# A change to a kernel

A Trainium2 kernel in raw Bass. Each change is traced through the code before it is run; then its result is given, and at the end why.

## The inputs

The reference program's inputs, by name, type and shape:

~~~text
x: float32 [32, 64, 1024]
itok_B_0_7: int32 [32]
L0_cond_W: float32 [1024, 1024]
L0_cond_Wr: float32 [8, 1024]
L0_cond_A: float32 [8, 16, 1024]
L0_cond_B: float32 [8, 1024, 16]
L0_ffn_W: float32 [1024, 1024]
L0_ffn_b: float32 [1024]
L0_ffn_A: float32 [4, 8, 1024]
L0_ffn_Bm: float32 [4, 1024, 8]
L0_ffn_Wr: float32 [4, 1024]
~~~

## The kernel

This version passes the check below. Parts that the changes do not touch are left out, as marked.

~~~python
import concourse.bass as bass
from concourse import mybir
from contextlib import ExitStack
def adaln_ffn_kernel(nc, part_2, part_1, part_3, part_4, tokens, gate_proj, mix_rows, language, out):
    F32 = mybir.dt.float32
    F32R = mybir.dt.float32r
    I32 = mybir.dt.int32
    U32 = mybir.dt.uint32
    ALU = mybir.AluOpType
    ACT = mybir.ActivationFunctionType
    AX = mybir.AxisListType
    P = 128
    BANK = 512
    D = out.shape[1]
    KC = D // P
    HALF = KC // 2
    TILES = out.shape[0] // P
    PAIRS = TILES // 2
    E1 = 8
    ER1 = gate_proj.shape[2] - E1
    R1 = ER1 // E1
    E2 = 4
    MIX = mix_rows.shape[0]
    ER2 = (MIX - 2) // 3
    R2 = ER2 // E2
    SMALL2 = E2 + ER2
    LANG_BIAS = 5.0
    HB = part_4.shape[2]
    HZ = D // 2
    HSEC = HB - HZ
    ROWS_A = HALF * P
    MCOLS = 2 * HB
    WIDE = 354
    HTAIL = HB - WIDE
    ZT = HZ - WIDE
    GH = (ER1 + E1) // 2
    NARROW = GH + HTAIL
    GATE_AT = WIDE - GH
    SEC_AT = GH + ZT
    STORED = 3 * P
    CUT = (0, 2 * P, HB)
    WARM_UP = 8
    STEPS_F = 7 * HALF
    RING = 6
    Q_P2, Q_P1, Q_P5, Q_P3, Q_P6, Q_P7, Q_P4 = range(7)
    C22, C11, C12, C21 = range(4)
    B11, B22, B21 = range(3)
    T1, T2, T3, T4 = range(4)
    S2, S1, S3, S4 = range(4)
    S_MADE = {S2: 2, S1: 2, S3: 3, S4: 4}
    S_NO_FIRST = {S2: 1, S1: 2, S3: 3, S4: 4}
    S_NO = {S2: 1, S3: 2, S1: 3, S4: 4}
    BANK_A, BANK_B, BANK_C, BANK_D, BANK_T, BANK_U, BANK_WARM = 3, 0, 1, 2, 4, 7, 7
    BANK_NA, BANK_NB, BANK_NC = 6, 7, 4
    FIRST_BANK = (0, 0, 1, 1)
    SECOND_BANK = (2, 3, 6, 7)
    RT_BANK = 4
    ctx = ExitStack()
    with ctx:
        def sb(name, shape, dt=F32):
            return ctx.enter_context(nc.sbuf_tensor(name, shape, dt))
        def sem(name):
            return ctx.enter_context(nc.semaphore(name))
        c0_high = sb("c0_high", [P, 2, HB], F32R)
        c0_low = sb("c0_low", [P, 2, HB], F32R)
        ct_high = sb("ct_high", [P, KC, 2, NARROW], F32R)
        ct_low = sb("ct_low", [P, KC, 2, NARROW], F32R)
        mix = sb("mix", [MIX, D], F32R)
        with nc.sbuf_tensor("c_plain", [P, 4, HALF, HB], F32) as c_plain:
            pass
        t_narrow = sb("t_narrow", [P, 4, HALF, HB], F32R)
        mix_is_low = sb("mix_is_low", [P, 1])
        mix_sign = sb("mix_sign", [P, 1])
        ident = sb("ident", [P, P])
        lang_i = sb("lang_i", [P, TILES], I32)
        lang_f = sb("lang_f", [P, TILES])
        expert_no = sb("expert_no", [P, E1])
        lang_bias = sb("lang_bias", [P, TILES, E1])
        logits = sb("logits", [P, 2, E1])
        top = sb("top", [P, 2, E1])
# ... lines 81 to 93 left out
        vt = sb("vt", [MIX, 2, P], F32R)
        rows = sb("rows", [P, 2, D])
        with nc.sbuf_tensor("bt_high", [P, KC, P], F32R) as bt_high, \
                nc.sbuf_tensor("bt_low", [P, KC, P], F32R) as bt_low:
            pass
        stage = sb("stage", [P, 2, D])
        IN_W = ROWS_A + P + HB
        with nc.sbuf_tensor("in_1", [P, HALF, IN_W], F32) as in_1, \
                nc.sbuf_tensor("in_2", [P, HALF, IN_W], F32) as in_2, \
                nc.sbuf_tensor("in_3", [P, HALF, 2 * ROWS_A + HB], F32) as in_3, \
                nc.sbuf_tensor("in_4", [P, HALF, HB], F32) as in_4, \
                nc.sbuf_tensor("a_sum", [P, HALF, ROWS_A], F32) as a_sum, \
                nc.sbuf_tensor("a_high", [P, RING, ROWS_A], F32R) as a_high, \
                nc.sbuf_tensor("a_low", [P, RING, ROWS_A], F32R) as a_low, \
                nc.sbuf_tensor("b_high", [P, RING, HB], F32R) as b_high, \
                nc.sbuf_tensor("b_low", [P, RING, HB], F32R) as b_low:
# ... lines 110 to 114 left out
        def block_pair(n, name, highs, lows):
            highs[n] = sb(name + "_high", [P, HALF, WIDE], F32R)
            lows[n] = sb(name + "_low", [P, HALF, WIDE], F32R)
        block_pair(B22, "c22", cw_high, cw_low)
        block_pair(T2, "t2", t_high, t_low)
# ... lines 120 to 125 left out
        vt_plain = sb("vt_plain", [ER2, 2, P])
        sb("unused", [P, HALF * (2 * IN_W + 2 * ROWS_A + HB) - 4 * KC * P - 6 * HALF * WIDE - 4 * HALF * P
                      - 2 * (ER1 + P + ER2 + 2 * HSEC + P)])
        block_pair(B11, "c11", cw_high, cw_low)
# ... lines 130 to 135 left out
        sums = ctx.enter_context(nc.psum_tensor("sums", [P, 8, BANK], F32))
# ... lines 137 to 149 left out
        A_OF = {Q_P2: a12, Q_P1: a11, Q_P5: s1, Q_P3: s4, Q_P6: s2, Q_P7: s3, Q_P4: a22}
        B_OF = {Q_P2: b21, Q_P1: b11, Q_P5: t1, Q_P3: b22, Q_P6: t2, Q_P7: t3, Q_P4: t4}
        LOW_RANK = {Q_P2: HALF, Q_P1: 0, Q_P5: 0, Q_P3: HALF}
# ... lines 153 to 162 left out
        TN_ORDER = (T1, T3, T2, T4)
# ... lines 164 to 174 left out
        mask_made = sem("mask_made")
        expert_made = sem("expert_made")
        first_high = sem("first_high")
        first_b_high = sem("first_b_high")
# ... lines 179 to 257 left out
        p7_done = sem("p7_done")
        r1_read = sem("r1_read")
        u2_read = sem("u2_read")
        u3_read = sem("u3_read")
        r22_read = sem("r22_read")
        top_ready = sem("top_ready")
        pair_exp_ready = sem("pair_exp_ready")
        u_ready = sem("u_ready")
        u_turned = sem("u_turned")
        u_half_turned = sem("u_half_turned")
        ut_half_high = sem("ut_half_high")
        ut_high_ready = sem("ut_high_ready")
        ut_low_ready = sem("ut_low_ready")
        y_small_ready = sem("y_small_ready")
        neg_max_ready = sem("neg_max_ready")
        y_exp_ready = sem("y_exp_ready")
        v_turned = sem("v_turned")
        v_rounded = sem("v_rounded")
        vt_ready = sem("vt_ready")
        tails_done = sem("tails_done")
        a_done = sem("a_done")
        b_done = sem("b_done")
        c_done = sem("c_done")
        d_done = sem("d_done")
        tails_out = sem("tails_out")
        a_out = sem("a_out")
        b_out = sem("b_out")
        c_out = sem("c_out")
        d_out = sem("d_out")
        stored = [sem("stored_0"), sem("stored_1")]
        stored_a = sem("stored_a")
        ones_made = sem("ones_made")
        s_first = stage[:, :, :].rearrange("p t (h k c) -> p (t h) k c", h=2, c=P)
        def as_f32(t):
            return t.bitcast(F32)
        def bank(n, a=0, b=WIDE):
            return sums[:, n, a:b]
        def narrow_bank(n):
            return sums[:, n, 0:NARROW]
        def tails(a, b):
            return sums[:, BANK_T:BANK_T + 2, 0:2 * NARROW].rearrange("p t (h c) -> p t h c", h=2)[:, :, :, a:b]
        def tail_of_tile(t, a, b):
            return sums[:, BANK_T + t, 0:2 * NARROW].rearrange("p (h c) -> p h c", h=2)[:, :, a:b]
        def z_of(t, a, b):
            return t.rearrange("p (h c) -> p h c", h=2)[:, :, a:b]
        rows_tail = rows[:, :, :].rearrange("p t (h c) -> p t h c", h=2)[:, :, :, WIDE:HZ]
        def wide_at(h):
            return slice(h * HZ, h * HZ + WIDE)
        def row_tile(dt):
            at = (dt + 2) % HALF * P
            return slice(at, at + P)
        def of_step(n):
            return n // HALF, n % HALF
        def row_sums(dt, p, a=0, b=None):
            b = CUT[p + 1] - CUT[p] if b is None else b
            if p == 0:
                return sums[:, FIRST_BANK[dt], dt % 2 * CUT[1] + a:dt % 2 * CUT[1] + b]
            return sums[:, SECOND_BANK[dt], a:b]
        def rt_sums(p, a=0, b=None):
            b = CUT[p + 1] - CUT[p] if b is None else b
            return sums[:, RT_BANK + p, a:b]
        def two_tiles(lower, p):
            if p == 0:
                return sums[:, FIRST_BANK[2 * lower], :].rearrange("p (t c) -> p t c", t=2)
            n = SECOND_BANK[2 * lower]
            return sums[:, n:n + 2, 0:HB - CUT[1]]
        def two_rows(c, lower, p):
            return c_plain[:, c, 2 * lower:2 * lower + 2, CUT[p]:CUT[p + 1]]
        def wide_of(c):
            return c_plain[:, c, :, 0:WIDE]
        def tail_of(c):
            return c_plain[:, c, :, WIDE:HB]
        def tail_part(t, c):
            h = HALF if c in (C21, C22) else 0
            return t[:, h:h + HALF, 1 if c in (C12, C22) else 0, GH:NARROW]
        def narrow_of(c):
            return c_plain[:, c, :, GATE_AT:HB]
        def ut_plain_at(partitions, c, n):
            h, c = divmod(c, P // 2)
            return narrow[partitions, :, h, c:c + n]
        def ut_plain_half(h):
            return narrow[:, :, h, 0:P // 2]
        def half_of(t, h):
            return t[:, :, h * P // 2:(h + 1) * P // 2]
        def stored_at(h):
            return slice(h * HZ, h * HZ + STORED)
        def sync_program(sp):
            sp.dma_start(in_2[:, 0, 2 * P:ROWS_A], part_2[0, :, 2 * P:ROWS_A]).then_inc(here_2_first[0], 16)
# ... lines 346 to 357 left out
            for odd in range(2):
                sp.dma_start(rows[:, odd, :], tokens[odd]).then_inc(x_here[odd], 16)
            def load_pair(j):
                sp.wait_ge(s_made, 4 * j)
                for odd in range(2):
                    sp.wait_ge(x_split[odd], j)
                    sp.dma_start(stage[:, odd, :], tokens[2 * j + odd]).then_inc(x_here[odd], 16)
            def store(j):
                sp.wait_ge(tails_out, j + 1)
                sp.wait_ge(a_out, j + 1)
                sp.wait_ge(c_out, j + 1)
                sp.dma_start(out[bass.ds(2 * j * P, P), :], rows[:, 0, :]).then_inc(stored[0], 16)
                sp.wait_ge(b_out, j + 1)
                sp.wait_ge(d_out, j + 1)
                sp.dma_start(out[bass.ds((2 * j + 1) * P, P), :], rows[:, 1, :]).then_inc(stored[1], 16)
            def store_last(j):
                def block_out(t, h):
                    at = stored_at(h)
                    return sp.dma_start(out[(2 * j + t) * P:(2 * j + t + 1) * P, at], rows[:, t, at])
                def tail_out(t):
                    return sp.dma_start(z_of(out[(2 * j + t) * P:(2 * j + t + 1) * P, :], STORED, HZ),
                                        z_of(rows[:, t, :], STORED, HZ))
                sp.wait_ge(tails_out, j + 1)
                tail_out(0).then_inc(stored[0], 16)
                tail_out(1).then_inc(stored[1], 16)
                sp.wait_ge(d_out, j + 1)
                block_out(1, 1).then_inc(stored[1], 16)
                sp.wait_ge(b_out, j + 1)
                block_out(1, 0).then_inc(stored[1], 16)
                sp.wait_ge(c_out, j + 1)
                block_out(0, 1).then_inc(stored[0], 16)
            sp.wait_ge(s_split, 4)
            load_pair(1)
            sp.wait_ge(cw_split, 3)
            sp.wait_ge(t_split, 4)
            for c in (C11, C12, C22, C21):
                k = HALF if c in (C21, C22) else 0
                a = GH if c in (C12, C22) else 0
                sp.dma_start(c_plain[:, c, :, GATE_AT:WIDE], gate_proj[:, k:k + HALF, a:a + GH])\
                    .then_inc(gate_again, 16)
            with sp.Fori(0, PAIRS - 2) as j:
                load_pair(j + 2)
                store(j)
            store(PAIRS - 2)
            store_last(PAIRS - 1)
        def gpsimd_program(pool):
            nc.gpsimd.memset(ident[:, :], 0.0).then_inc(ident_made, 1)
            pool.wait_ge(ident_made, 1)
            nc.gpsimd.affine_select(out=ident[:, :], in_=ident[:, :], compare_op=ALU.not_equal, fill=1.0,
                                    base=0, pattern=[[-1, P]], channel_multiplier=1).then_inc(ident_made, 1)
            nc.gpsimd.iota(expert_no[:, :], pattern=[[1, E1]], base=0, channel_multiplier=0,
                           allow_small_or_imprecise_dtypes=True).then_inc(expert_made, 1)
            nc.gpsimd.memset(mix_is_low[:, :], 0.0).then_inc(mask_made, 1)
            pool.wait_ge(mask_made, 1)
            nc.gpsimd.memset(mix_is_low[2 * ER2:3 * ER2, :], 1.0).then_inc(mask_made, 1)
            pool.wait_ge(mask_made, 2)
            nc.gpsimd.affine_select(out=mix_is_low[:, :], in_=mix_is_low[:, :], compare_op=ALU.not_equal, fill=1.0,
                                    base=-(MIX - 1), pattern=[[0, 1]], channel_multiplier=1).then_inc(mask_made, 1)
            pool.wait_ge(mask_made, 3)
            nc.gpsimd.tensor_scalar(mix_sign[:, :], mix_is_low[:, :], -2.0, 1.0, ALU.mult, ALU.add)\
                .then_inc(mask_made, 1)
            pool.wait_ge(lang_here, 16)
            nc.gpsimd.tensor_copy(lang_f[:, :], lang_i[:, :]).then_inc(lang_made, 1)
# ... lines 421 to 423 left out
        def scalar_program(act):
# ... lines 425 to 428 left out
            def copy(out_, in_):
                return nc.scalar.activation(out_, in_, ACT.Copy)
# ... lines 431 to 437 left out
            def round_step(n):
# ... lines 439 to 441 left out
                if q == Q_P2:
                    act.wait_ge(here_2[k], 16)
                elif q == Q_P1:
                    act.wait_ge(here_1[k], 16)
                elif q == Q_P5:
                    act.wait_ge(f_s1, k + 1)
                    act.wait_ge(f_t1, k + 1)
                elif q == Q_P3:
                    act.wait_ge(f_s4, k + 1)
                    act.wait_ge(here_4[k], 16)
                elif q == Q_P6:
                    act.wait_ge(f_s2, k + 1)
                    act.wait_ge(f_t2, k + 1)
                elif q == Q_P7:
                    act.wait_ge(f_s3, k + 1)
                    act.wait_ge(f_t3, k + 1)
                else:
                    act.wait_ge(f_t4, k + 1)
                ins = copy(a_high[:, n % RING, :], A_OF[q][:, k, :])
# ... lines 461 to 467 left out
            def copy_out(q, c):
                for lower in range(2):
                    act.wait_ge(lower_done if lower else upper_done, q + 1)
                    for p in range(2):
                        copy(two_rows(c, lower, p), two_tiles(lower, p)).then_inc(copied_out, 1)
            def round_x(j, odd, x=stage):
                act.wait_ge(x_here[odd], 16 * j + 16)
                copy(st_high[:, odd, :, :].rearrange("p k c -> p (k c)"), x[:, odd, :]).then_inc(x_rounded[odd], 1)
            def round_s(j, n, plain=s_plain):
                act.wait_ge(s_made, 4 * j + S_MADE[n])
                copy(s_high[:, n, :, :], plain[:, n, :, :]).then_inc(s_rounded, 1)
            def round_tail(c):
                copy(tail_part(ct_high, c), tail_of(c)).then_inc(ct_rounded, 1)
            def round_block(n, c):
                copy(cw_high[n][:, :, :], wide_of(c)).then_inc(cw_rounded, 1)
            def round_t(n, c):
                copy(t_high[n][:, :, :], wide_of(c)).then_inc(t_rounded, 1)
# ... lines 485 to 517 left out
            round_step(20)
            round_x(0, 0, rows)
            round_x(0, 1, rows)
            for n in range(21, 23):
                round_step(n)
# ... lines 523 to 548 left out
            def round_tn(n, made):
                act.wait_ge(made, 1)
                copy(tn_high[n], narrow_of(C12 if n == T3 else C11)).then_inc(tn_rounded, 1)
            def round_next(j, n, done):
                act.wait_ge(done, j)
                round_s(j, n)
            def pair(j, first=False, second=False, last=False):
# ... lines 556 to 563 left out
                if steady:
                    act.wait_ge(tails_out, j)
                    act.wait_ge(p1n_done, j - 1)
                    copy(narrow[:, 1, 0, :], narrow_bank(BANK_NA)).then_inc(r1n_read, 1)
# ... lines 568 to 574 left out
                if not first:
                    act.wait_ge(stored[1], 16 * j)
                act.wait_ge(p1_done, j + 1)
                copy(rows[:, 1, wide_at(0)], bank(BANK_A)).then_inc(r1_read, 1)
                if first:
                    act.wait_ge(t4_made, 1)
# ... lines 581 to 590 left out
                if steady and not last:
                    copy(half_of(ut_high, 1), ut_plain_half(1)).then_inc(ut_high_ready, 1)
                else:
                    copy(ut_high[:, :, :], ut_psum).then_inc(ut_high_ready, 1)
                if second:
                    round_tn(T4, t4n_made)
                    round_next(j + 1, S2, p6_done)
                act.wait_ge(neg_max_ready, j + 1)
                for t in range(2):
                    ins = nc.scalar.activation(y_exp[:, t, :], sec[:, t, 0:E2], ACT.Exp,
                                               bias=neg_max[:, t:t + 1], accum_out=y_sum[:, t:t + 1])
                ins.then_inc(y_exp_ready, 1)
                if not steady:
                    act.wait_ge(p2_done, j + 1)
                    round_x(j + 1, 0)
                act.wait_ge(v_turned, j + 1)
                copy(vt[2 * ER2:3 * ER2, :, :], vt_plain[0:ER2, :, :])
                copy(vt[0:ER2, :, :], vt_plain[0:ER2, :, :]).then_inc(v_rounded, 1)
                if not first and not last:
                    round_next(j + 1, S3, p7_done)
                if not steady:
                    if not first:
                        act.wait_ge(stored[0], 16 * j)
                    act.wait_ge(tails_done, j + 1)
                    copy(rows_tail, tails(GH, SEC_AT)).then_inc(tails_out, 1)
                if not last:
                    act.wait_ge(p4_done, j + 1)
                    round_x(j + 1, 1)
                if not first:
                    act.wait_ge(stored[0], 16 * j)
                act.wait_ge(a_done, j + 1)
                copy(rows[:, 0, wide_at(0)], bank(BANK_A)).then_inc(a_out, 1)
                if first:
                    round_next(j + 1, S2, p6_done)
                    round_next(j + 1, S3, p7_done)
                if not last:
                    round_next(j + 1, S1, p5_done)
            pair(0, first=True)
            pair(1, second=True)
            with act.Fori(2, PAIRS - 1) as j:
                pair(j)
            pair(PAIRS - 1, last=True)
            act.wait_ge(a_out, PAIRS)
            act.wait_ge(tails_out, PAIRS)
            act.dma_start(out[(TILES - 2) * P:(TILES - 1) * P, stored_at(0)], rows[:, 0, stored_at(0)])\
                .then_inc(stored_a, 16)
        def vector_program(dve):
            dve.wait_ge(ident_made, 2)
            nc.vector.tensor_scalar(vt[3 * ER2:MIX, :, :], ident[3 * ER2:MIX, :].unsqueeze(1).to_broadcast([2, 2, P]),
                                    0.0, 1.0, ALU.mult, ALU.add).then_inc(ones_made, 1)
            def low_part(dst, src, high):
                return nc.vector.tensor_tensor(dst, src, as_f32(high), ALU.subtract)
            def minus(dst, a, b):
                return nc.vector.tensor_tensor(dst, a, b, ALU.subtract)
            dve.wait_ge(here_2_first[1], 16)
            nc.vector.tensor_copy(b_high[:, 0, 0:CUT[1]], b21[:, 0, 0:CUT[1]]).then_inc(first_b_high, 1)
            dve.wait_ge(first_high, 1)
            low_part(a_low[:, 0, 2 * P:ROWS_A], a12[:, 0, 2 * P:ROWS_A], a_high[:, 0, 2 * P:ROWS_A])\
                .then_inc(first_low, 1)
            dve.wait_ge(first_b_high, 1)
            low_part(b_low[:, 0, 0:CUT[1]], b21[:, 0, 0:CUT[1]], b_high[:, 0, 0:CUT[1]]).then_inc(first_low, 1)
            dve.wait_ge(first_high, 2)
            low_part(a_low[:, 0, 0:2 * P], a12[:, 0, 0:2 * P], a_high[:, 0, 0:2 * P]).then_inc(first_low, 1)
            dve.wait_ge(first_high, 3)
            low_part(b_low[:, 0, CUT[1]:HB], b21[:, 0, CUT[1]:HB], b_high[:, 0, CUT[1]:HB]).then_inc(first_low, 1)
            dve.wait_ge(first_high, 4)
            low_part(bt_low[:, HALF, :], low_rank_in[Q_P2][:, 0, :], bt_high[:, HALF, :]).then_inc(op_split, 1)
            def split_step(n):
                q, k = of_step(n)
                dve.wait_ge(op_a_high, n)
                low_part(a_low[:, n % RING, :], A_OF[q][:, k, :], a_high[:, n % RING, :])
                if q in (Q_P2, Q_P1):
                    c = LOW_RANK[q] + k
                    low_part(bt_low[:, c, :], low_rank_in[q][:, k, :], bt_high[:, c, :])
                dve.wait_ge(op_b_high, n - 1)
                low_part(b_low[:, n % RING, :], B_OF[q][:, k, :], b_high[:, n % RING, :]).then_inc(op_split, 1)
            def add_identity(c):
                at = c * HALF * HB
                diagonal = c_plain[:, :, :, :].rearrange("p b k c -> p (b k c)")[:, at:at + HALF * (HB + P)]
                diagonal = diagonal.rearrange("p (k c) -> p k c", c=HB + P)[:, :, 0:P]
                return nc.vector.tensor_tensor(diagonal, diagonal, ident[:, :].unsqueeze(1).to_broadcast([P, HALF, P]),
                                               ALU.add)
            def make_s1_t1(k):
                dve.wait_ge(here_3[k], 16)
                nc.vector.tensor_tensor(s1[:, k, :], a21[:, k, :], a22[:, k, :], ALU.add).then_inc(f_s1, 1)
                minus(t1[:, k, :], b12[:, k, :], b11[:, k, :]).then_inc(f_t1, 1)
            def make_s2(k):
                dve.wait_ge(f_s1, k + 1)
                minus(s2[:, k, :], s1[:, k, :], a11[:, k, :]).then_inc(f_s2, 1)
            def make_s4(k, n=1):
                dve.wait_ge(f_s2, k + n)
                minus(s4[:, k:k + n, :], a12[:, k:k + n, :], s2[:, k:k + n, :]).then_inc(f_s4, n)
            def make_t2(k, n=1):
                for i in range(k, k + n):
                    dve.wait_ge(here_4[i], 16)
                dve.wait_ge(f_t1, k + n)
                minus(t2[:, k:k + n, :], b22[:, k:k + n, :], t1[:, k:k + n, :]).then_inc(f_t2, n)
            def make_s3():
                dve.wait_ge(f_s1, HALF)
                minus(s3, a11, a21).then_inc(f_s3, HALF)
            def make_t3():
                dve.wait_ge(f_t1, HALF)
                minus(t3, b22, b12).then_inc(f_t3, HALF)
            def make_t4():
                dve.wait_ge(f_t2, HALF)
                minus(t4, b21, t2).then_inc(f_t4, HALF)
            def add_out(q, c, lower, onto):
                if lower:
                    dve.wait_ge(stepped, (q + 1) * HALF)
                else:
                    dve.wait_ge(upper_done, q + 1)
                for p in range(2):
                    nc.vector.tensor_tensor(two_rows(c, lower, p), two_tiles(lower, p), two_rows(onto, lower, p),
                                            ALU.add).then_inc(added_out, 1)
            def split_x(j, odd, x=stage):
                dve.wait_ge(x_rounded[odd], j + 1)
                low_part(st_low[:, odd, :, :].rearrange("p k c -> p (k c)"), x[:, odd, :],
                         st_high[:, odd, :, :].rearrange("p k c -> p (k c)")).then_inc(x_split[odd], 1)
            def split_s(j, n, plain=s_plain, no=S_NO):
                dve.wait_ge(s_rounded, 4 * j + no[n])
                low_part(s_low[:, n, :, :], plain[:, n, :, :], s_high[:, n, :, :]).then_inc(s_split, 1)
            TAIL_ORDER = (C11, C12, C22, C21)
            def add_s(j, n, plain, x=stage):
                def block_of(odd, h):
                    return x[:, odd, h * HALF * P:(h + 1) * HALF * P]
                def s_of(n):
                    return plain[:, n, :, :].rearrange("p k c -> p (k c)")
                if n == S1:
# ... lines 719 to 722 left out
                    nc.vector.tensor_tensor(s_of(S1), block_of(1, 0), block_of(1, 1), ALU.add).then_inc(s1_made, 1)
                elif n == S2:
                    dve.wait_ge(s1_made, j + 1)
                    minus(s_of(S2), s_of(S1), block_of(0, 0)).then_inc(s_made, 2)
                elif n == S3:
                    minus(s_of(S3), block_of(0, 0), block_of(1, 0)).then_inc(s_made, 1)
                else:
                    dve.wait_ge(s_made, 4 * j + 2)
                    minus(s_of(S4), block_of(0, 1), s_of(S2)).then_inc(s_made, 1)
            MADE = (S1, S2, S3, S4)
            def split_tail(c):
                dve.wait_ge(ct_rounded, TAIL_ORDER.index(c) + 1)
                low_part(tail_part(ct_low, c), tail_of(c), tail_part(ct_high, c)).then_inc(ct_split, 1)
            def split_block(n, c):
                dve.wait_ge(cw_rounded, n + 1)
                low_part(cw_low[n][:, :, :], wide_of(c), cw_high[n][:, :, :]).then_inc(cw_split, 1)
            def split_t(n, c):
                dve.wait_ge(t_rounded, n + 1)
                low_part(t_low[n][:, :, :], wide_of(c), t_high[n][:, :, :]).then_inc(t_split, 1)
            def make_t(dst, a, b, made):
                minus(wide_of(dst), wide_of(a), wide_of(b)).then_inc(made, 1)
# ... lines 744 to 765 left out
            make_t2(0)
            dve.wait_ge(rt_read, 1)
            dve.wait_ge(stepped, (Q_P1 + 1) * HALF)
            nc.vector.tensor_tensor(c0_sum[:, 0:CUT[1]], rt_sums(0), c0_sum[:, 0:CUT[1]], ALU.add).then_inc(c0_added, 1)
            nc.vector.tensor_tensor(c0_sum[:, CUT[1]:HB], rt_sums(1), c0_sum[:, CUT[1]:HB], ALU.add)\
                .then_inc(c0_added, 1)
            make_t2(1)
            dve.wait_ge(c0_rounded, 1)
            low_part(c0_low[:, 0, :], c0_sum, c0_high[:, 0, :]).then_inc(c0_split, 1)
            split_step(12)
            make_t2(2, 2)
            split_step(13)
            make_s3()
            dve.wait_ge(gate_high, 1)
            low_part(ct_low[:, :, :, 0:GH], gate_in.rearrange("p (k h c) -> p k h c", k=KC, h=2),
                     ct_high[:, :, :, 0:GH]).then_inc(gate_split, 1)
            split_step(14)
            dve.wait_ge(copied_out, 4 * (Q_P1 + 1))
            nc.vector.tensor_tensor(c_plain[:, C11, :, :], c_plain[:, C11, :, :], c_plain[:, C21, :, :], ALU.add)\
                .then_inc(c11_made, 1)
            dve.wait_ge(c11_made, 1)
            add_identity(C11).then_inc(c11_made, 1)
            dve.wait_ge(mix_high, 1)
            dve.wait_ge(mask_made, 4)
            nc.vector.tensor_scalar(mix_in, mix_in, mix_is_low[0:MIX, 0:1], None, ALU.mult).then_inc(mix_masked, 1)
            dve.wait_ge(mix_masked, 1)
            nc.vector.scalar_tensor_tensor(out=mix[:, :], in0=as_f32(mix[:, :]), scalar=mix_sign[0:MIX, 0:1],
                                           in1=mix_in, op0=ALU.mult, op1=ALU.add).then_inc(mix_split, 1)
            split_step(15)
            make_t3()
            dve.wait_ge(lang_made, 1)
            dve.wait_ge(expert_made, 1)
            nc.vector.tensor_tensor(lang_bias[:, :, :], lang_f[:, :].unsqueeze(2).to_broadcast([P, TILES, E1]),
                                    expert_no[:, :].unsqueeze(1).to_broadcast([P, TILES, E1]),
                                    ALU.is_equal).then_inc(lang_matched, 1)
            split_tail(C11)
            split_step(16)
            make_t4()
            for n in range(17, 20):
                split_step(n)
            dve.wait_ge(copied_out, 4 * (Q_P5 + 1))
            add_identity(C22).then_inc(ident_added, 1)
            dve.wait_ge(stepped, (Q_P3 + 1) * HALF)
            for n in MADE:
                add_s(0, n, s_first, rows)
            dve.wait_ge(c0_rounded, 2)
            low_part(c0_low[:, 1, 0:CUT[1]], rt_sums(0), c0_high[:, 1, 0:CUT[1]])
            low_part(c0_low[:, 1, CUT[1]:HB], rt_sums(1), c0_high[:, 1, CUT[1]:HB]).then_inc(c0_split, 1)
            split_step(20)
            split_x(0, 0, rows)
            split_x(0, 1, rows)
            split_step(21)
            split_step(22)
            dve.wait_ge(copied_out, 4 * (Q_P3 + 1))
            add_out(Q_P6, C12, 0, C12)
            add_out(Q_P6, C12, 1, C12)
            split_step(23)
            split_block(B11, C11)
            dve.wait_ge(added_out, 4)
            make_t(C11, C12, C11, t1_made)
            split_step(24)
            split_step(25)
            split_tail(C12)
# ... lines 829 to 849 left out
            def make_tn(dst, a, b, made):
                minus(narrow_of(dst), narrow_of(a), narrow_of(b)).then_inc(made, 1)
            def split_tn(n):
                dve.wait_ge(tn_rounded, TN_ORDER.index(n) + 1)
                low_part(tn_low[n], narrow_of(C12 if n == T3 else C11), tn_high[n]).then_inc(tn_split, 1)
            def add_sums(dst, n, onto):
                return nc.vector.tensor_tensor(dst, n, onto, ALU.add)
            STEPS = 10
            BLOCK = 32
            def turn_u(j):
                dve.wait_ge(u_ready, j + 1)
                for h in range(2):
                    for q in range(h * P // BLOCK // 2, (h + 1) * P // BLOCK // 2):
                        rows_at = slice(q * BLOCK, (q + 1) * BLOCK)
                        for i in range(P // BLOCK):
                            at = slice(i * BLOCK, (i + 1) * BLOCK)
                            ins = nc.vector.transpose(ut_plain_at(at, q * BLOCK, BLOCK), u[rows_at, :, at])
                    ins.then_inc((u_half_turned, u_turned)[h], 1)
            def pair(j, first=False, second=False, last=False):
# ... lines 869 to 872 left out
                def link(ins):
                    step[0] += 1
                    ins.then_inc(vec, 1)
                    dve.wait_ge(vec, base + step[0])
                def next_s(n):
                    if not last:
                        add_s(j + 1, n, s_plain)
# ... lines 880 to 894 left out
                if steady:
# ... lines 896 to 912 left out
                    gate_logits = narrow[:, :, :, GH - E1 // 2:GH]
                else:
                    dve.wait_ge(narrow_ready, j + 1)
                    gate_logits = tails(GH - E1 // 2, GH)
# ... lines 917 to 941 left out
                HE = E1 // 2
                for t in range(2):
                    proj = narrow[:, t, :, 0:HE * R1] if steady else tail_of_tile(t, 0, HE * R1)
                    ins = nc.vector.scalar_tensor_tensor(
                        out=u[:, t, :].rearrange("p (h e r) -> p h e r", h=2, e=HE),
# ... lines 947 to 954 left out
                def add_u3():
                    if not first:
                        dve.wait_ge(stored[1], 16 * j)
                    dve.wait_ge(p7_done, j + 1)
                    add_sums(rows[:, 1, wide_at(1)], bank(BANK_B), rows[:, 1, wide_at(0)]).then_inc(u3_read, 1)
                def add_r22():
                    dve.wait_ge(u3_read, j + 1)
                    dve.wait_ge(p5_done, j + 1)
                    add_sums(rows[:, 1, wide_at(1)], bank(BANK_C), rows[:, 1, wide_at(1)]).then_inc(r22_read, 1)
                if not first:
                    dve.wait_ge(stored[0], 16 * j)
                dve.wait_ge(r1_read, j + 1)
                dve.wait_ge(p6_done, j + 1)
                add_sums(rows[:, 0, wide_at(1)], bank(BANK_B), rows[:, 1, wide_at(0)]).then_inc(u2_read, 1)
                if turning:
                    turn_u(j)
# ... lines 971 to 973 left out
                if turning:
                    low_part(half_of(ut_low, 1), ut_plain_half(1), half_of(ut_high, 1)).then_inc(ut_low_ready, 1)
                else:
                    low_part(ut_low[:, :, :], ut_psum, ut_high[:, :, :]).then_inc(ut_low_ready, 1)
                if turning:
# ... lines 979 to 992 left out
                if steady:
                    link(add_sums(sec_halves, tails(SEC_AT, NARROW), narrow[:, :, :, SEC_AT:NARROW]))
                else:
                    link(nc.vector.tensor_copy(sec_halves, tails(SEC_AT, NARROW)))
                nc.vector.tensor_reduce(neg_max[:, :], sec[:, :, 0:E2], AX.X, ALU.max,
# ... lines 998 to 1024 left out
                if second:
                    split_tn(T4)
                if not last:
                    split_x(j + 1, 0)
                if first:
                    next_s(S1)
                    next_s(S2)
                if second:
                    split_s(j + 1, S2)
                if steady:
                    dve.wait_ge(tails_done, j + 1)
                    add_sums(rows_tail, tails(GH, SEC_AT), narrow[:, :, :, GH:SEC_AT]).then_inc(tails_out, 1)
                if second:
                    split_s(j + 1, S3)
                if first:
                    next_s(S3)
                    next_s(S4)
                dve.wait_ge(r22_read, j + 1)
                dve.wait_ge(d_done, j + 1)
                add_sums(rows[:, 1, wide_at(1)], bank(BANK_D), rows[:, 1, wide_at(1)]).then_inc(d_out, 1)
                dve.wait_ge(b_done, j + 1)
                add_sums(rows[:, 1, wide_at(0)], bank(BANK_B), rows[:, 1, wide_at(0)]).then_inc(b_out, 1)
                if turning:
                    split_s(j + 1, S3)
                if not last:
                    split_x(j + 1, 1)
                if first:
                    split_s(j + 1, S2)
                    split_s(j + 1, S3)
                dve.wait_ge(c_done, j + 1)
                add_sums(rows[:, 0, wide_at(1)], bank(BANK_C), rows[:, 0, wide_at(1)]).then_inc(c_out, 1)
                assert step[0] == STEPS, step
            pair(0, first=True)
            pair(1, second=True)
            with dve.Fori(2, PAIRS - 1) as j:
                pair(j)
            pair(PAIRS - 1, last=True)
        def tensor_program(pe):
            def mm(out_, lhs, rhs, start=False, stop=False):
                return nc.tensor.matmul(out_, lhs, rhs, start=start, stop=stop, skip_group_check=True)
            def pe_loop(start, end):
                return nc.Fori(start, end, engines=(mybir.EngineType.PE,), hint_back_edge=True)
            HH, HL, LH = range(3)
            ones = nc.const_aps.tensor(1.0, [P, BANK], mybir.dt.bfloat16)
            for n in range(WARM_UP):
                w = BANK if n < WARM_UP - 1 else BANK // 2
                last = mm(bank(BANK_WARM, 0, w), ones[:, 0:P], ones[:, 0:w], start=True, stop=True)
            last.then_inc(warm, 1)
            BEGINS = (Q_P2, Q_P1, Q_P6)
            RT_BEGINS = (Q_P2, Q_P1)
            def rows_product(n, dt, p, kind):
                q, k = of_step(n)
                lhs = (a_high, a_high, a_low)[kind]
                rhs = (b_high, b_low, b_high)[kind]
                return mm(row_sums(dt, p), lhs[:, n % RING, row_tile(dt)], rhs[:, n % RING, CUT[p]:CUT[p + 1]],
                          start=q in BEGINS and k == 0 and kind == HH and (p == 1 or dt % 2 == 0))
            def tiles_product(n, lower, p):
                for kind in (HH, HL, LH):
                    for dt in (2 * lower, 2 * lower + 1):
                        last = rows_product(n, dt, p, kind)
                return last
            def low_rank_product(n):
                q, k = of_step(n)
                for p in range(2):
                    for kind in (HH, HL, LH):
                        lhs = (bt_high, bt_high, bt_low)[kind]
                        rhs = (b_high, b_low, b_high)[kind]
                        last = mm(rt_sums(p), lhs[:, LOW_RANK[q] + k, :], rhs[:, n % RING, CUT[p]:CUT[p + 1]],
                                  start=q in RT_BEGINS and k == 0 and kind == HH)
                return last
# ... lines 1095 to 1133 left out
            for n in range(2, STEPS_F):
                q, k = of_step(n)
                pe.wait_ge(op_split, n + 1)
                for lower in range(2):
# ... lines 1138 to 1143 left out
                    if k == HALF - 1:
                        if not lower:
                            last.then_inc(upper_done, 1)
                        elif q in LOW_RANK:
                            last.then_inc(lower_done, 1)
                if q in LOW_RANK:
                    if k == 0 and q in (Q_P1, Q_P5):
                        pe.wait_ge(*((rt_read, 1) if q == Q_P1 else (c0_added, 2)))
                    last = low_rank_product(n)
                last.then_inc(stepped, 1)
# ... lines 1154 to 1156 left out
            def tail(odd, chunks):
                for k in chunks:
                    for kind in (HH, HL, LH):
                        lhs = (st_high, st_high, st_low)[kind]
                        rhs = (ct_high, ct_low, ct_high)[kind]
                        last = mm(tail_of_tile(odd, 0, NARROW), lhs[:, odd, k, :], rhs[:, k, :, :],
                                  start=k == 0 and kind == HH, stop=k == KC - 1 and kind == LH)
                return last
            def wide(n, a_high, a_low, a_at, b_high, b_low, fresh):
                for k in range(HALF):
                    for kind in (HH, HL, LH):
                        lhs = (a_high, a_high, a_low)[kind]
                        rhs = (b_high, b_low, b_high)[kind]
                        last = mm(bank(n), lhs[:, a_at[0], a_at[1] + k, :], rhs[:, k, :],
                                  start=fresh and k == 0 and kind == HH, stop=k == HALF - 1 and kind == LH)
                return last
            def of_x(n, odd, h, b_high, b_low, fresh):
                return wide(n, st_high, st_low, (odd, h * HALF), b_high, b_low, fresh)
            def of_s(n, s, b_high, b_low, fresh):
                return wide(n, s_high, s_low, (s, 0), b_high, b_low, fresh)
            def narrow_product(n, a_high, a_low, a_at, b_high, b_low, fresh):
                for k in range(HALF):
                    for kind in (HH, HL, LH):
                        lhs = (a_high, a_high, a_low)[kind]
                        rhs = (b_high, b_low, b_high)[kind]
                        last = mm(narrow_bank(n), lhs[:, a_at[0], a_at[1] + k, :], rhs[:, k, :],
                                  start=fresh and k == 0 and kind == HH, stop=k == HALF - 1 and kind == LH)
                return last
            def narrow_of_x(n, odd, h, b_high, b_low, fresh):
                return narrow_product(n, st_high, st_low, (odd, h * HALF), b_high, b_low, fresh)
            def narrow_of_s(n, s, b_high, b_low, fresh):
                return narrow_product(n, s_high, s_low, (s, 0), b_high, b_low, fresh)
            def lora(n, t, h, fresh=False):
                for i, (lhs, rhs) in enumerate(((ut_high, c0_high), (ut_high, c0_low), (ut_low, c0_high))):
                    last = mm(bank(n), lhs[:, t, :], rhs[:, h, 0:WIDE], start=fresh and i == 0)
                return last
            def lora_tail(t, fresh):
                for i, (lhs, rhs) in enumerate(((ut_high, c0_high), (ut_high, c0_low), (ut_low, c0_high))):
                    last = mm(tail_of_tile(t, GH, NARROW), lhs[:, t, :], rhs[:, :, WIDE:HB], start=fresh and i == 0)
                return last
            def mixed(n, t, h):
                return mm(bank(n), vt[:, t, :], mix[:, wide_at(h)])
            def mixed_tails(j):
                pe.wait_ge(vt_ready, j + 1)
                for t in range(2):
                    last = mm(tail_of_tile(t, GH, SEC_AT), vt[:, t, :], z_of(mix[:, :], WIDE, HZ))
                last.then_inc(tails_done, 1)
            def product_5(j, first=False):
                if first:
                    pe.wait_ge(t_split, T1 + 1)
                pe.wait_ge(s_split, 4 * j + (S_NO_FIRST if first else S_NO)[S1])
                if not first:
                    pe.wait_ge(c_out, j)
                of_s(BANK_C, S1, t_high[T1], t_low[T1], True).then_inc(p5_done, 1)
            def narrow_products(j):
# ... lines 1212 to 1219 left out
                narrow_of_s(BANK_NB, S3, tn_high[T3], tn_low[T3], False).then_inc(p7n_done, 1)
                pe.wait_ge(tails_out, j)
                pe.wait_ge(s_split, 4 * j + S_NO[S1])
                narrow_of_s(BANK_NC, S1, tn_high[T1], tn_low[T1], True).then_inc(p5n_done, 1)
# ... lines 1224 to 1228 left out
            def product_3(j):
                pe.wait_ge(s_split, 4 * j + 4)
                pe.wait_ge(r22_read, j + 1)
                of_s(BANK_C, S4, cw_high[B22], cw_low[B22], False).then_inc(p3_done, 1)
            def pair(j, first=False, second=False, last=False):
                steady = not first and not second
                turning = steady and not last
                s_no = S_NO_FIRST if first else S_NO
                if steady:
                    narrow_products(j)
                elif first:
                    pe.wait_ge(x_split[0], 1)
                    pe.wait_ge(ct_split, 2)
# ... lines 1242 to 1246 left out
                    tail(1, range(HALF, KC)).then_inc(narrow_ready, 1)
                else:
                    pe.wait_ge(tails_out, j)
                    pe.wait_ge(x_split[0], j + 1)
                    tail(0, range(KC))
                    pe.wait_ge(x_split[1], j + 1)
                    tail(1, range(KC)).then_inc(narrow_ready, 1)
                if first:
                    pe.wait_ge(added_out, 12)
                    pe.wait_ge(cw_split, B11 + 1)
                else:
                    pe.wait_ge(a_out, j)
                of_x(BANK_A, 0, 0, cw_high[B11], cw_low[B11], True).then_inc(p1_done, 1)
                if first:
                    pe.wait_ge(t_split, T2 + 1)
                pe.wait_ge(s_split, 4 * j + s_no[S2])
                if not first:
                    pe.wait_ge(b_out, j)
                of_s(BANK_B, S2, t_high[T2], t_low[T2], True).then_inc(p6_done, 1)
                if first:
                    product_5(j, first=True)
                def turn_u():
                    pe.wait_ge(u_ready, j + 1)
                    for t in range(2):
                        last = nc.tensor.transpose(ut_psum[:, t, :], u[:, t, :], ident[:, :])
                    last.then_inc(u_turned, 1)
                def small_y():
                    pe.wait_ge(ut_low_ready, j + 1)
                    for t in range(2):
                        last = lora_tail(t, steady)
                    last.then_inc(y_small_ready, 1)
                if not steady:
                    turn_u()
                pe.wait_ge(r1_read, j + 1)
                if first:
                    pe.wait_ge(cw_split, B21 + 1)
                of_x(BANK_A, 0, 1, cw_high[B21], cw_low[B21], False).then_inc(p2_done, 1)
                if last:
                    turn_u()
                if not steady:
                    small_y()
                if first:
                    pe.wait_ge(t_split, T3 + 1)
                pe.wait_ge(s_split, 4 * j + s_no[S3])
                pe.wait_ge(u2_read, j + 1)
                of_s(BANK_B, S3, t_high[T3], t_low[T3], False).then_inc(p7_done, 1)
                if turning:
                    product_5(j)
                if steady:
                    small_y()
                lora(BANK_A, 0, 0)
                if second or last:
                    product_5(j)
                if not first:
                    pe.wait_ge(d_out, j)
                lora(BANK_D, 1, 1, fresh=True)
                if first:
                    pe.wait_ge(t_split, T4 + 1)
                pe.wait_ge(u3_read, j + 1)
                of_x(BANK_B, 1, 1, t_high[T4], t_low[T4], False).then_inc(p4_done, 1)
                if turning:
                    lora(BANK_B, 1, 0)
                    product_3(j)
                    mixed_tails(j)
                elif last:
                    mixed_tails(j)
                    lora(BANK_B, 1, 0)
                else:
                    lora(BANK_B, 1, 0)
                    mixed_tails(j)
                mixed(BANK_A, 0, 0).then_inc(a_done, 1)
                mixed(BANK_D, 1, 1).then_inc(d_done, 1)
                mixed(BANK_B, 1, 0).then_inc(b_done, 1)
                if not turning:
                    product_3(j)
                lora(BANK_C, 0, 1)
                mixed(BANK_C, 0, 1).then_inc(c_done, 1)
            pair(0, first=True)
            pair(1, second=True)
            with pe_loop(2, PAIRS - 1) as j:
                pair(j)
            pair(PAIRS - 1, last=True)
        sync_program(nc.sync)
        gpsimd_program(nc.gpsimd)
        scalar_program(nc.scalar)
        vector_program(nc.vector)
        tensor_program(nc.tensor)
        def last_stores(sp):
            sp.wait_ge(stored_a, 16)
            sp.wait_ge(stored[0], 16 * (PAIRS + 1))
            sp.wait_ge(stored[1], 16 * (PAIRS + 2))
        last_stores(nc.sync)
def kernel(**inputs):
    import numpy as np
    import concourse.bacc as bacc
    from concourse.bass_utils import run_bass_kernel_spmd
    P = 128
    x = np.asarray(inputs["x"])
    batch, seq, D = x.shape
    KC = D // P
    H = D // 2
    tokens = batch * seq
    tiles = tokens // P
    W, Wr, A, B = (np.asarray(inputs["L0_cond_" + n]) for n in ("W", "Wr", "A", "B"))
    Wf, bf, Af, Bm, Wrf = (np.asarray(inputs["L0_ffn_" + n]) for n in ("W", "b", "A", "Bm", "Wr"))
    z, sec = Wf.T, np.concatenate([Wrf, Af.reshape(-1, D)], axis=0).T
    cut = sec.shape[1] // 2
    half_1 = np.concatenate([z[:, :H], sec[:, :cut]], axis=1)
    half_2 = np.concatenate([z[:, H:], sec[:, cut:]], axis=1)
    b_t = B.transpose(1, 0, 2).reshape(D, -1)
    def chunks(*parts):
        return np.concatenate(parts, axis=1).reshape(H // P, P, -1)
    def turned(block):
        return np.roll(block, 2 * P, axis=1)
    part_1 = chunks(turned(W[:H, :H]), half_1[:H], b_t[:H])
    part_2 = chunks(turned(W[H:, :H]), half_1[H:], b_t[H:])
    part_3 = chunks(turned(W[:H, H:]), turned(W[H:, H:]), half_2[:H])
    part_4 = chunks(half_2[H:])
    x_t = x.reshape(tiles, P, KC, P).transpose(0, 3, 2, 1).reshape(tiles, P, D)
    experts = len(Wr) // 2
    gate_rows = [r for e in (0, experts) for r in (A[e:e + experts].reshape(-1, D), Wr[e:e + experts])]
    gate_proj = np.concatenate(gate_rows, axis=0).T.reshape(KC, P, -1).transpose(1, 0, 2)
    bm_t = Bm.transpose(0, 2, 1).reshape(-1, D)
    mix_rows = np.concatenate([bm_t, bm_t, bm_t, bf[None], bf[None]], axis=0)
    language = np.repeat(np.asarray(inputs["itok_B_0_7"]), seq).reshape(tiles, P).T
    arrays = dict(part_2=part_2, part_1=part_1, part_3=part_3, part_4=part_4, tokens=x_t, gate_proj=gate_proj,
                  mix_rows=mix_rows, language=language)
    arrays = {n: np.ascontiguousarray(a) for n, a in arrays.items()}
    nc = bacc.Bacc("TRN2", target_bir_lowering=False, num_devices=1, dynamic_dma_scratch_size=2048)
    args = [nc.dram_tensor(n, a.shape, mybir.dt.from_np(a.dtype), kind="ExternalInput").ap()
            for n, a in arrays.items()]
    out = nc.dram_tensor("out", (tokens, D), mybir.dt.float32, kind="ExternalOutput").ap()
    adaln_ffn_kernel(nc, *args, out)
    r = run_bass_kernel_spmd(nc, [arrays], core_ids=[0])
    return r.results[0]["out"].reshape(batch, seq, D)
~~~

## The check

Each version is built for the chip and then run in the instruction-level simulator with its race detector on. The run must end, and the outputs must be finite and agree with the reference within bounds. A version can fail by a data race, a semaphore race, a deadlock, NaN or inf, wrong values, a read of memory that it has not written, or a refusal by the build. The simulator fills memory that was never written with NaN and refuses most reads of bytes that still belong to an earlier tile. The race detector takes semaphore waits and drains, with what follows from them, as order. Queue order serves between TensorE's matmuls and transposes, except in the row-tile case below; on another engine it does not order a compute instruction's write after an earlier compute instruction's read, whatever the distance. It also counts as data races, when nothing orders them, two engines on one PSUM bank and 32-partition quadrant, reads included; two matmuls from different row tiles of one tiling mode into one bank and quadrant; and two Pool instructions in which different Q7 cores both read or both write the same 16 partitions, the cores being counted from each operand's start partition. A wait on an engine's compute instruction covers its earlier compute instructions. Most reads of SBUF or PSUM bytes last written under another tensor's name are refused, padding included.

## Change 1, to the kernel above

~~~diff
--- before.py
+++ after.py
@@ -38,6 +38,7 @@
     GATE_AT = WIDE - GH
     SEC_AT = GH + ZT
     STORED = 3 * P
+    A_CUT = 192
     CUT = (0, 2 * P, HB)
     WARM_UP = 8
     STEPS_F = 7 * HALF
@@ -286,6 +287,7 @@
         d_out = sem("d_out")
         stored = [sem("stored_0"), sem("stored_1")]
         stored_a = sem("stored_a")
+        a_rest_out = sem("a_rest_out")
         ones_made = sem("ones_made")
         s_first = stage[:, :, :].rearrange("p t (h k c) -> p (t h) k c", h=2, c=P)
         def as_f32(t):
@@ -386,6 +388,9 @@
                 block_out(1, 0).then_inc(stored[1], 16)
                 sp.wait_ge(c_out, j + 1)
                 block_out(0, 1).then_inc(stored[0], 16)
+                sp.wait_ge(a_rest_out, 1)
+                sp.dma_start(out[2 * j * P:(2 * j + 1) * P, A_CUT:STORED], rows[:, 0, A_CUT:STORED])\
+                    .then_inc(stored[0], 16)
             sp.wait_ge(s_split, 4)
             load_pair(1)
             sp.wait_ge(cw_split, 3)
@@ -619,7 +624,10 @@
                 if not first:
                     act.wait_ge(stored[0], 16 * j)
                 act.wait_ge(a_done, j + 1)
-                copy(rows[:, 0, wide_at(0)], bank(BANK_A)).then_inc(a_out, 1)
+                if last:
+                    copy(rows[:, 0, 0:A_CUT], bank(BANK_A, 0, A_CUT)).then_inc(a_out, 1)
+                else:
+                    copy(rows[:, 0, wide_at(0)], bank(BANK_A)).then_inc(a_out, 1)
                 if first:
                     round_next(j + 1, S2, p6_done)
                     round_next(j + 1, S3, p7_done)
@@ -631,9 +639,7 @@
                 pair(j)
             pair(PAIRS - 1, last=True)
             act.wait_ge(a_out, PAIRS)
-            act.wait_ge(tails_out, PAIRS)
-            act.dma_start(out[(TILES - 2) * P:(TILES - 1) * P, stored_at(0)], rows[:, 0, stored_at(0)])\
-                .then_inc(stored_a, 16)
+            act.dma_start(out[(TILES - 2) * P:(TILES - 1) * P, 0:A_CUT], rows[:, 0, 0:A_CUT]).then_inc(stored_a, 16)
         def vector_program(dve):
             dve.wait_ge(ident_made, 2)
             nc.vector.tensor_scalar(vt[3 * ER2:MIX, :, :], ident[3 * ER2:MIX, :].unsqueeze(1).to_broadcast([2, 2, P]),
@@ -794,7 +800,6 @@
             split_step(15)
             make_t3()
             dve.wait_ge(lang_made, 1)
-            dve.wait_ge(expert_made, 1)
             nc.vector.tensor_tensor(lang_bias[:, :, :], lang_f[:, :].unsqueeze(2).to_broadcast([P, TILES, E1]),
                                     expert_no[:, :].unsqueeze(1).to_broadcast([P, TILES, E1]),
                                     ALU.is_equal).then_inc(lang_matched, 1)
@@ -1053,6 +1058,9 @@
                     split_s(j + 1, S3)
                 dve.wait_ge(c_done, j + 1)
                 add_sums(rows[:, 0, wide_at(1)], bank(BANK_C), rows[:, 0, wide_at(1)]).then_inc(c_out, 1)
+                if last:
+                    dve.wait_ge(a_done, j + 1)
+                    nc.vector.tensor_copy(rows[:, 0, A_CUT:WIDE], bank(BANK_A, A_CUT, WIDE)).then_inc(a_rest_out, 1)
                 assert step[0] == STEPS, step
             pair(0, first=True)
             pair(1, second=True)
@@ -1294,7 +1302,8 @@
                     product_5(j)
                 if steady:
                     small_y()
-                lora(BANK_A, 0, 0)
+                if not last:
+                    lora(BANK_A, 0, 0)
                 if second or last:
                     product_5(j)
                 if not first:
@@ -1308,19 +1317,20 @@
                     lora(BANK_B, 1, 0)
                     product_3(j)
                     mixed_tails(j)
-                elif last:
-                    mixed_tails(j)
-                    lora(BANK_B, 1, 0)
                 else:
                     lora(BANK_B, 1, 0)
                     mixed_tails(j)
-                mixed(BANK_A, 0, 0).then_inc(a_done, 1)
+                if not last:
+                    mixed(BANK_A, 0, 0).then_inc(a_done, 1)
                 mixed(BANK_D, 1, 1).then_inc(d_done, 1)
                 mixed(BANK_B, 1, 0).then_inc(b_done, 1)
                 if not turning:
                     product_3(j)
                 lora(BANK_C, 0, 1)
                 mixed(BANK_C, 0, 1).then_inc(c_done, 1)
+                if last:
+                    lora(BANK_A, 0, 0)
+                    mixed(BANK_A, 0, 0).then_inc(a_done, 1)
             pair(0, first=True)
             pair(1, second=True)
             with pe_loop(2, PAIRS - 1) as j:
@@ -1333,7 +1343,7 @@
         tensor_program(nc.tensor)
         def last_stores(sp):
             sp.wait_ge(stored_a, 16)
-            sp.wait_ge(stored[0], 16 * (PAIRS + 1))
+            sp.wait_ge(stored[0], 16 * (PAIRS + 2))
             sp.wait_ge(stored[1], 16 * (PAIRS + 2))
         last_stores(nc.sync)
 def kernel(**inputs):
~~~

### Trace

1. The diff, hunk by hunk.
- `A_CUT = 192`, a column index inside `WIDE = 354` and `STORED = 384`.
- New semaphore `a_rest_out`.
- `store_last`: a new SP DMA of `rows[:, 0, 192:384]` after `a_rest_out >= 1`, adding 16 to `stored[0]`.
- ScalarE `pair`: in the last pair the copy out of `BANK_A` (bank 3) shrinks to columns 0:192.
- ScalarE tail: the wait on `tails_out` goes; the DMA shrinks to `rows[:, 0, 0:192]`.
- VectorE: `dve.wait_ge(expert_made, 1)` goes before the read of `expert_no`.
- VectorE `pair`, last: a new `tensor_copy` from bank 3 columns 192:354 into `rows[:, 0, 192:354]`, after `a_done`.
- TensorE, last pair: `lora(BANK_A, 0, 0)` and `mixed(BANK_A, 0, 0)` move to the end; `lora(BANK_B, 1, 0)` now precedes `mixed_tails`.
- `last_stores`: `stored[0]` target rises to `16 * (PAIRS + 2)`.

2. Is the read of `expert_no` still ordered after its write? The Pool program runs `iota(expert_no...)` with `expert_made`, then the mask instructions, then `tensor_copy(lang_f, lang_i).then_inc(lang_made, 1)`. The iota is earlier on the Pool engine than the copy. VectorE keeps `dve.wait_ge(lang_made, 1)` directly before the `is_equal`, and earlier waits `mask_made >= 4`, whose increments also come from Pool instructions after the iota. By the check, a wait on an engine's compute instruction covers its earlier compute instructions. The Trainium skill, "GPSIMD Engine Reference", warns that consecutive Pool instructions are no barrier between Q7 cores, but an instruction completes only when all eight cores are done, and each core handles its instructions in FIFO order; so completion of the `lang_f` copy follows every core's share of the iota. `dve.wait_ge(lang_made, 1)` closes it. `expert_made` is then incremented once and waited on by no printed line; one increment with no wait cannot be met ambiguously.

3. Counts on `stored[0]`. `store(j)` runs for j = 0 .. PAIRS-3 in the loop and once for PAIRS-2: PAIRS-1 DMAs. `store_last` adds `tail_out(0)`, `block_out(0, 1)` and the new DMA: PAIRS+2 in all, which matches the new final wait, the full total. The intermediate waits `stored[0] >= 16 * j` go up to j = PAIRS-1. `tail_out(0)` is issued after `tails_out >= PAIRS`; that increment, and the compute waits on `16 * (PAIRS-1)`, stand as before. The new DMA comes later than both older ones on SP, so it adds no earlier way to reach a count. `stored[1]` is PAIRS-1+3 = PAIRS+2, unchanged.

4. Coverage of the last even tile of `out`. First half: 0:192 from the ScalarE DMA, 192:384 from the new SP DMA, 384:HZ from `tail_out(0)`. Second half: `block_out(0, 1)` and `tail_out(0)`. The ranges are disjoint and complete. Who writes the sources? `rows[:, 0, 0:192]`: the ScalarE copy, ordered before its DMA by `act.wait_ge(a_out, PAIRS)`; `a_out` gets one increment per pair, PAIRS in total. `rows[:, 0, 192:354]`: the new VectorE copy, ordered by `a_rest_out`. `rows[:, 0, 354:384]`: part of `rows_tail` (`WIDE:HZ`), ordered by `sp.wait_ge(tails_out, j + 1)` at the head of `store_last`. The dropped `tails_out` wait on ScalarE guarded columns 354:384, which that DMA no longer reads, so its removal is safe.

5. Write after read on `rows[:, 0, 192:354]`. The previous reader is `store(PAIRS-2)`. VectorE passes `dve.wait_ge(stored[0], 16 * j)` earlier in the same pair, with j = PAIRS-1, which is the total of all earlier even stores. That wait precedes the new copy on the queue and orders it. Operands are fp32 PSUM in, fp32 SBUF out, 128 partitions by 162 columns on both sides, one PSUM input: legal for VectorE.

6. Accumulation in bank 3 in the last pair. `of_x(BANK_A, 0, 0, ..., True)` starts the group; after `r1_read`, `of_x(BANK_A, 0, 1, ..., False)` adds; then lora and mixed add at the end. Does any `start=True` matmul fall on bank 3 between? `product_5` starts bank 1, `lora(BANK_D, 1, 1, fresh=True)` bank 2, `lora_tail(t, steady)` banks 4 and 5. None names bank 3; `ut_psum` is defined in left-out lines. The moved lora reads `ut_high`, `ut_low`, waited for in `small_y()` earlier on TensorE; the moved mixed reads `vt`, waited for in `mixed_tails`. No later pair rewrites them. The sum has the same terms.

7. Bank B order. `lora(BANK_B, 1, 0)` now runs before `mixed_tails`, following `of_x(BANK_B, 1, 1, ...)`, which waited `u3_read`. VectorE next reads bank 0 only after `b_done`. No conflict arises there.

8. Deadlock? `a_done` = PAIRS now fires after `c_done`. Before it TensorE needs `r22_read`, `s_split`, `vt_ready`, `u3_read`. On ScalarE the wait `a_done >= j + 1` is the final wait of the last pair; `v_rounded` and `y_exp_ready` come before it. On VectorE the new wait is the last in the program. Nothing TensorE needs lies behind either wait. Parts of `pair`, `narrow_products`, `sync_program` and `gpsimd_program` are left out and are not relied on. No cycle shows.

9. The two readers of bank 3 in the last pair.
ScalarE: `act.wait_ge(a_done, j + 1)`, then `copy(rows[:, 0, 0:A_CUT], bank(BANK_A, 0, A_CUT)).then_inc(a_out, 1)`; it reads `sums[:, 3, 0:192]`, bytes 0 to 768 of the bank, partitions 0 to 127.
VectorE: `dve.wait_ge(a_done, j + 1)`, then `tensor_copy(rows[:, 0, A_CUT:WIDE], bank(BANK_A, A_CUT, WIDE))`; it reads `sums[:, 3, 192:354]`, bytes 768 to 1416 of the same 2 KiB bank, the same four quadrants.
Does a wait put one after the other? VectorE's waits just before the copy are `r22_read`, `d_done`, `b_done`, `c_done`, `a_done`: its own or TensorE's. It has no wait on `a_out`. Could a TensorE increment carry the ScalarE copy? That copy itself follows `a_done` = PAIRS, the last TensorE increment, so every TensorE instruction precedes it. Any left-out VectorE wait stands earlier in the pair and feeds TensorE work ahead of `a_done`; the printed lines between `c_out` and the copy are complete. In the other direction, ScalarE has no wait on `a_rest_out`; only SP waits for it. Both instructions are released by the same increment. The Trainium skill, "PSUM — Partial Sum Buffer", states that a ScalarE read and a VectorE read on one bank and quadrant collide even at disjoint columns, and the check counts two engines on one bank and quadrant as a data race, reads included.

10. Weighing. The removed `expert_made` wait is covered by `lang_made`; the counts, output coverage, accumulation and liveness close in steps 3 to 8. The build should accept the operands. The one open fault is the unordered pair of reads of PSUM bank 3 by ScalarE and VectorE at the end of the last pair. It lacks an ordering on every schedule, so the race detector is expected to report it as a bank conflict before the run can finish cleanly.

Verdict before the run: it fails with a data race (chance of passing: 4 in 100).

### Result

The version failed with a data race.

~~~text
PsumBankConflict: PSUM bank conflict (core 0): Activation READ(sums) and the earlier DVE READ(sums) both use PSUM bank 3, partitions 0-31, and nothing orders them: the earlier instruction is DVE instruction #594 and engine Activation is only synchronized with DVE instructions through #589.
Prior Instruction I-1260 : DVE TensorCopy wait:S[a_done]>=8 out=[dt.float32@rows_set+192:[[2048, 128], [1, 162]]] in=[dt.float32@sums_set+1728:[[4096, 128], [1, 162]]]  update:S[a_rest_out]++1
Current Instruction I-552 : ACT Activation wait:S[a_done]>=8 out=[dt.float32@rows_set:[[2048, 128], [1, 192]]] in=[dt.float32@sums_set+1536:[[4096, 128], [1, 192]], 0, 1, 0] func=ActivationFunctionType.Copy  update:S[a_out]++1
~~~

## Trying a fix

Step 9 found this fault. DVE #594 reads `sums_set+1728` and the Activation copy `sums_set+1536`, both in bank 3 and both released by `a_done` >= 8; Activation is synchronized only through DVE #589. VectorE needs a wait on `a_out`, which leaves the ScalarE copy and DMA undelayed.

~~~diff
--- before.py
+++ after.py
@@ -1061,4 +1061,5 @@
                 if last:
                     dve.wait_ge(a_done, j + 1)
+                    dve.wait_ge(a_out, j + 1)
                     nc.vector.tensor_copy(rows[:, 0, A_CUT:WIDE], bank(BANK_A, A_CUT, WIDE)).then_inc(a_rest_out, 1)
                 assert step[0] == STEPS, step
~~~

The eighth `a_out` increment comes only from the last ScalarE copy, so VectorE's read of bank 3 now follows it. No later `a_out` increment exists. That copy needs `a_done` and earlier stores, and nothing behind VectorE's new wait, since `c_out` is already given; no cycle shows. What remains is a fault that the first hid, in the `stored[0]` counts or the dropped `expert_made` wait, but steps 2 and 3 hold. Chance of passing: 93 in 100.

The patched version passed the check.

The pass confirms that `dve.wait_ge(a_out, j + 1)` orders the two bank 3 reads without a deadlock; the patched version was not run on a chip. The wait cures the fault and gives up the overlap of the two copies, while every hunk of the change stays. A ScalarE wait on `a_rest_out` could order them the other way. The dropped `expert_made` wait passed only together with the rest.

## Why change 1 failed

The deciding rule is in the check: two engines on one PSUM bank and quadrant must be ordered, reads included. The Trainium skill, "PSUM — Partial Sum Buffer", adds that such colliding reads raise `PSUM_COLLISION` and mostly return wrong data, so on the chip the values would be at risk whenever the two reads overlap. Before the change ScalarE was the sole reader of `BANK_A` after `a_done`.

The trace in hindsight. The forecast before the run of change 1 was right, and step 9 decided it; its byte ranges recount correctly (192 × 4 = 768, 354 × 4 = 1416). Steps 6 and 8 leaned partly on left-out lines (`ut_psum`, parts of `pair`). The patched version keeps the TensorE reordering, the split stores with their counts and the dropped `expert_made` wait, and it passed, so the run agrees with steps 2 to 8 in the simulator. The trace named no second fault, and none showed.

To carry over. When a change splits the evacuation of one PSUM bank between ScalarE and VectorE, check that a wait, or a chain of waits, orders one read after the other. Disjoint columns and a shared wait on the TensorE producer do not keep them apart on the same bank and quadrant.
